# Closing the write order on the buffer that receives the Wvu high part in the last token tile, and moving the output scale factors from the Vector engine to the Pool engine

A Trainium2 kernel in raw Bass, reviewed for correctness before it was run.

## The reference

~~~python
import numpy as np
import jax
import jax.numpy as jnp
def _softmax(x, axis=-1):
    return jax.nn.softmax(x, axis=axis)
def _gelu(x):
    return jax.nn.gelu(x, approximate=True)
def _silu(x):
    return jax.nn.silu(x)
def _sigmoid(x):
    return jax.nn.sigmoid(x)
def _layernorm(x, axis=-1, eps=1e-05):
    m = jnp.mean(x, axis=axis, keepdims=True)
    v = jnp.var(x, axis=axis, keepdims=True)
    return (x - m) / jnp.sqrt(v + eps)
def _scatter_add(tgt, idx, src, axis=0):
    return tgt.at[idx].add(src)
def _segment_sum(src, seg, n):
    return jax.ops.segment_sum(src, seg, n)
kernel_name = 'mk_flamingo_gated_d1_seqx_r2_6e1307'
def setup_inputs(seed: int=0):
    np.random.seed(seed)
    _w = jnp.asarray
    def _rec_inputs():
        import jax
        import jax.numpy as jnp
        _rk = jax.random.key(seed)
        x = -7.109e-05 + 0.9999 * jax.random.normal(jax.random.fold_in(_rk, 1), (4, 1024, 2048), jnp.float32)
        _lenS = 1024 - jax.random.randint(jax.random.fold_in(_rk, 7), (4,), 0, max(1, 1024 // 4) + 1, jnp.int32)
        _lenS2 = 64 - jax.random.randint(jax.random.fold_in(_rk, 8), (4,), 0, max(1, 64 // 4) + 1, jnp.int32)
        _ctx_4096P = jax.random.normal(jax.random.fold_in(_rk, 11), (4, 16, 2048), jnp.float32)
        _ctx_4096c = jax.random.dirichlet(jax.random.fold_in(_rk, 511), 0.3 * jnp.ones((16,), jnp.float32), (4, 64))
        _ctx_4096t = jnp.einsum('bsk,bkd->bsd', _ctx_4096c, _ctx_4096P)
        _ctx_4096t = _ctx_4096t * jax.lax.rsqrt(jnp.mean(jnp.square(_ctx_4096t)) + 1e-12) * 0.953939
        ctx_4096 = -2.6191e-05 + 0.999952 * (_ctx_4096t + 0.3 * jax.random.normal(jax.random.fold_in(_rk, 611), (4, 64, 2048), jnp.float32))
        _g = jax.random.normal(jax.random.fold_in(_rk, 9001), (2, 1), jnp.float32)
        _g = jnp.sign(_g) * jnp.maximum(jnp.abs(_g), 1.0) + (_g == 0) * 1.0
        g_xattn = _g[0]
        g_ffn = _g[1]
        return (x, ctx_4096, g_xattn, g_ffn)
    x, ctx_4096, g_xattn, g_ffn = _rec_inputs()
    def _L0_xattn_setup():
        import jax, jax.numpy as jnp
        import numpy as np
        TEXT_DIM = 2048
        FEATURE_DIM = 2048
        def _xavier_uniform(key, shape):
            fan_in, fan_out = (shape[1], shape[0])
            limit = float(np.sqrt(6.0 / (fan_in + fan_out)))
            return jax.random.uniform(key, shape, jnp.float32, -limit, limit)
        key = jax.random.key(seed)
        k1, k2, k3, k4 = jax.random.split(key, 4)
        text = jax.random.normal(k1, (8, 1024, TEXT_DIM), jnp.float32)
        features = jax.random.normal(k2, (8, 288, FEATURE_DIM), jnp.float32)
        Wq = _xavier_uniform(k3, (FEATURE_DIM, TEXT_DIM))
        bq = jnp.zeros((FEATURE_DIM,), jnp.float32)
        Wk = _xavier_uniform(k4, (FEATURE_DIM, FEATURE_DIM))
        bk = jnp.zeros((FEATURE_DIM,), jnp.float32)
        return {'text': text, 'features': features, 'Wq': Wq, 'bq': bq, 'Wk': Wk, 'bk': bk}
    _L0_xattn_all = _L0_xattn_setup()
    _L0_xattn_in = {k: v for k, v in _L0_xattn_all.items() if k in ('Wq', 'bq', 'Wk', 'bk')}
    del _L0_xattn_all
    def _L0_ffn_setup():
        import jax, jax.numpy as jnp
        import numpy as np
        HID, BOT, RDIM, NSLOT, K, VB = (2048, 64, 48, 512, 8, 128)
        TAU_LOW, TAU_HIGH, EARLY_EXIT = (0.5, 2.0, 0.05)
        def _uncertainty(h, Wu1, bu1, Wu2, bu2):
            var = jnp.var(h, axis=-1)
            log_var = jnp.log1p(var)
            norm_var = log_var / (jnp.mean(log_var) + 1e-06)
            learned = (jax.nn.gelu(h @ Wu1.T + bu1) @ Wu2.T + bu2)[..., 0]
            return jnp.clip(norm_var * 0.5 + jax.nn.sigmoid(learned) * 2.5, 0.0, 5.0)
        key = jax.random.key(seed)
        ks = jax.random.split(key, 12)
        B, S = (2, 1024)
        return {'hidden_states': jax.random.normal(ks[0], (B, S, HID), dtype=jnp.float32), 'Wq': jax.random.normal(ks[1], (BOT, HID), dtype=jnp.float32) / np.sqrt(HID), 'Wr': jax.random.normal(ks[2], (RDIM, BOT), dtype=jnp.float32) / np.sqrt(BOT), 'aux_keys': jax.random.normal(ks[3], (NSLOT, BOT), dtype=jnp.float32) * 0.01, 'aux_values': jax.random.normal(ks[4], (NSLOT, HID), dtype=jnp.float32) * 0.02, 'Wvd': jax.random.normal(ks[5], (VB, HID), dtype=jnp.float32) * 0.1 / np.sqrt(HID), 'Wvu': jax.random.normal(ks[6], (HID, VB), dtype=jnp.float32) * 0.1 / np.sqrt(VB), 'Wu1': jax.random.normal(ks[7], (HID // 4, HID), dtype=jnp.float32) / np.sqrt(HID), 'bu1': jnp.zeros((HID // 4,), dtype=jnp.float32), 'Wu2': jax.random.normal(ks[8], (1, HID // 4), dtype=jnp.float32) * 0.01, 'bu2': jnp.zeros((1,), dtype=jnp.float32), 'gate_w1': jnp.float32(0.5), 'gate_bias': jnp.float32(-1.0), 'log_rel': jnp.zeros((NSLOT,), dtype=jnp.float32)}
    _L0_ffn_all = _L0_ffn_setup()
    _L0_ffn_in = {k: v for k, v in _L0_ffn_all.items() if k in ('Wq', 'Wr', 'aux_keys', 'aux_values', 'Wvd', 'Wvu', 'Wu1', 'bu1', 'Wu2', 'bu2', 'gate_w1', 'gate_bias', 'log_rel')}
    del _L0_ffn_all
    return {'x': x, 'ctx_4096': ctx_4096, 'g_xattn': g_xattn, 'g_ffn': g_ffn, 'L0_xattn_Wq': _L0_xattn_in['Wq'], 'L0_xattn_bq': _L0_xattn_in['bq'], 'L0_xattn_Wk': _L0_xattn_in['Wk'], 'L0_xattn_bk': _L0_xattn_in['bk'], 'L0_ffn_Wq': _L0_ffn_in['Wq'], 'L0_ffn_Wr': _L0_ffn_in['Wr'], 'L0_ffn_aux_keys': _L0_ffn_in['aux_keys'], 'L0_ffn_aux_values': _L0_ffn_in['aux_values'], 'L0_ffn_Wvd': _L0_ffn_in['Wvd'], 'L0_ffn_Wvu': _L0_ffn_in['Wvu'], 'L0_ffn_Wu1': _L0_ffn_in['Wu1'], 'L0_ffn_bu1': _L0_ffn_in['bu1'], 'L0_ffn_Wu2': _L0_ffn_in['Wu2'], 'L0_ffn_bu2': _L0_ffn_in['bu2'], 'L0_ffn_gate_w1': _L0_ffn_in['gate_w1'], 'L0_ffn_gate_bias': _L0_ffn_in['gate_bias'], 'L0_ffn_log_rel': _L0_ffn_in['log_rel']}
def reference(x, ctx_4096, g_xattn, g_ffn, L0_xattn_Wq, L0_xattn_bq, L0_xattn_Wk, L0_xattn_bk, L0_ffn_Wq, L0_ffn_Wr, L0_ffn_aux_keys, L0_ffn_aux_values, L0_ffn_Wvd, L0_ffn_Wvu, L0_ffn_Wu1, L0_ffn_bu1, L0_ffn_Wu2, L0_ffn_bu2, L0_ffn_gate_w1, L0_ffn_gate_bias, L0_ffn_log_rel):
    import jax
    import jax.numpy as jnp
    def _L0_xattn_ref(text, features, Wq, bq, Wk, bk):
        import jax, jax.numpy as jnp
        import numpy as np
        TEXT_DIM = 2048
        FEATURE_DIM = 2048
        def _xavier_uniform(key, shape):
            fan_in, fan_out = (shape[1], shape[0])
            limit = float(np.sqrt(6.0 / (fan_in + fan_out)))
            return jax.random.uniform(key, shape, jnp.float32, -limit, limit)
        Q = jnp.einsum('btx,dx->btd', text, Wq) + bq
        K = jnp.einsum('bpx,dx->bpd', features, Wk) + bk
        scale = 1.0 / jnp.sqrt(jnp.asarray(K.shape[-1], K.dtype))
        scores = jnp.einsum('btd,bpd->btp', Q, K) * scale
        attn = jax.nn.softmax(scores, axis=-1)
        attended = jnp.einsum('btp,bpd->btd', attn, features)
        return attended
    def _L0_ffn_ref(hidden_states, Wq, Wr, aux_keys, aux_values, Wvd, Wvu, Wu1, bu1, Wu2, bu2, gate_w1, gate_bias, log_rel):
        import jax, jax.numpy as jnp
        import numpy as np
        HID, BOT, RDIM, NSLOT, K, VB = (2048, 64, 48, 512, 8, 128)
        TAU_LOW, TAU_HIGH, EARLY_EXIT = (0.5, 2.0, 0.05)
        def _uncertainty(h, Wu1, bu1, Wu2, bu2):
            var = jnp.var(h, axis=-1)
            log_var = jnp.log1p(var)
            norm_var = log_var / (jnp.mean(log_var) + 1e-06)
            learned = (jax.nn.gelu(h @ Wu1.T + bu1) @ Wu2.T + bu2)[..., 0]
            return jnp.clip(norm_var * 0.5 + jax.nn.sigmoid(learned) * 2.5, 0.0, 5.0)
        query = hidden_states @ Wq.T
        rq = query @ Wr.T
        rk = aux_keys @ Wr.T
        router_scores = jnp.einsum('bsr,nr->bsn', rq, rk) / np.sqrt(RDIM) + log_rel
        top_scores, top_idx = jax.lax.top_k(router_scores, K)
        sel_keys = aux_keys[top_idx]
        attn = jnp.einsum('bsd,bskd->bsk', query, sel_keys) / np.sqrt(BOT) + log_rel[top_idx]
        w = jax.nn.softmax(attn, axis=-1)
        sel_vals = aux_values[top_idx]
        aux_out = jnp.einsum('bsk,bskh->bsh', w, sel_vals)
        aux_out = aux_out @ Wvd.T @ Wvu.T
        u = _uncertainty(hidden_states, Wu1, bu1, Wu2, bu2)
        u_norm = jnp.clip((u - TAU_LOW) / (TAU_HIGH - TAU_LOW), 0.0, 1.0)
        gate = jax.nn.sigmoid(gate_w1 * u_norm + gate_bias)
        gate = jnp.where(gate < EARLY_EXIT, 0.0, gate)
        return hidden_states + gate[..., None] * aux_out
    x = x + jnp.tanh(g_xattn[0]) * _L0_xattn_ref(_layernorm(x, axis=-1), ctx_4096, L0_xattn_Wq, L0_xattn_bq, L0_xattn_Wk, L0_xattn_bk)
    x = x + jnp.tanh(g_ffn[0]) * _L0_ffn_ref(_layernorm(x, axis=-1), L0_ffn_Wq, L0_ffn_Wr, L0_ffn_aux_keys, L0_ffn_aux_values, L0_ffn_Wvd, L0_ffn_Wvu, L0_ffn_Wu1, L0_ffn_bu1, L0_ffn_Wu2, L0_ffn_bu2, L0_ffn_gate_w1, L0_ffn_gate_bias, L0_ffn_log_rel)
    return x
_drawn_inputs = setup_inputs
def setup_inputs(seed=0):
    import zlib
    import numpy as np
    out = dict(_drawn_inputs(seed))
    spreads = {'L0_xattn_bq': (0.0, 0.313),
     'L0_xattn_bk': (0.0, 0.8),
     'L0_ffn_bu1': (0.0, 0.8),
     'L0_ffn_log_rel': (0.0, 0.8)}
    factors = {'L0_ffn_Wq': 8.0,
     'L0_ffn_Wr': 8.0,
     'L0_ffn_aux_keys': 8.0,
     'L0_ffn_aux_values': 8.0,
     'L0_ffn_Wvd': 8.0,
     'L0_ffn_Wvu': 8.0,
     'L0_ffn_Wu1': 8.0,
     'L0_ffn_Wu2': 8.0}
    for name, (base, spread) in spreads.items():
        noise = np.random.default_rng([zlib.crc32(name.encode()), seed]).standard_normal(out[name].shape)
        drawn = base * np.exp(spread * noise) if base else spread * noise
        out[name] = jnp.asarray(drawn.astype(out[name].dtype))
    for name, factor in factors.items():
        out[name] = (out[name] * factor).astype(out[name].dtype)
    return out
~~~

## The kernel before

This version failed with a data race:

~~~text
RaceCondition: Single-core race (core 0)
WRITE(wvu_part1) without proper synchronization with prior op WRITE(k_rows3) which is Activation instruction #621, but this WRITE is only synchronized with Activation instructions through #617.
Prior Instruction I-3698 : ACT Activation wait:S[tk_mean]>=32 out=[dt.float32@k_rows3_set:[[2048, 128], [1, 2048]], dt.float32@tk_row_squares1_set:[[1, 128], [1, 1]]] in=[dt.float32@k_rows3_set:[[2048, 128], [1, 2048]], dt.float32@tk_mean_var1_set:[[2, 128], [1, 1]], -1, 0] func=ActivationFunctionType.Square  update:S[tk_squares]++1
Current Instruction I-3700 : ACT Activation wait:S[k_wvu_in]>=16 out=[dt.float32r@wvu_part1_set:[[2048, 128], [1, 2048]]] in=[dt.float32@wvu_part0_set:[[2048, 128], [1, 2048]], 0, 1, 0] func=ActivationFunctionType.Copy  update:S[k_wvu_hi]++1
~~~

Parts that the change does not touch are left out, as marked.

~~~python
from contextlib import ExitStack
import concourse.bass as bass
from concourse import mybir
P = 128
D = 2048
KC = D // P
BATCH, SEQ, NCTX = 4, 1024, 64
TILES = BATCH * SEQ // P
PAIRS = TILES // 2
CR = BATCH * NCTX
HU = 512
BOT, RDIM, NSLOT, VB, TOPK = 64, 48, 512, 128, 8
QN = 512
QUADS, LANES = 4, 32
WQ_RING = 4
GROUPS = KC // 4
UA = 128
UB = HU - UA
QC = 2 * NCTX
BW = QC + BOT + UA
CWN = NCTX + BOT + HU
FFN_RING = 4
OUT_RING = 8
W_SLOTS = 3
CTX_PARTS = 4
EPS = 1e-5
TAU_LOW, TAU_HIGH, EARLY_EXIT = 0.5, 2.0, 0.05
ATT_SCALE = 1.0 / float(D) ** 0.5
OUT_OF_RANGE = -1.0e30
PICKED = 1.0e30
ALU = mybir.AluOpType
ACT = mybir.ActivationFunctionType
AX = mybir.AxisListType
# ... lines 34 to 47 left out
class Memory:
    def __init__(self, nc, ctx, tag):
        self.nc, self.ctx, self.tag = nc, ctx, tag
    def sb(self, name, shape, dt=F32):
        return self.ctx.enter_context(self.nc.sbuf_tensor(f"{self.tag}_{name}", shape, dt))
    def ps(self, name, shape=(P, QN), dt=F32):
        return self.ctx.enter_context(self.nc.psum_tensor(f"{self.tag}_{name}", list(shape), dt))
    def sem(self, name):
        return self.ctx.enter_context(self.nc.semaphore(f"{self.tag}_{name}"))
# ... lines 57 to 62 left out
def keys_stage(nc, io, scr, keep, m, mem):
# ... lines 64 to 85 left out
    C = 2 * GROUPS
    def load(sp, n, u):
        sp.dma_start(rows[u][:], wk[bass.ds(n, 1)].rearrange("o p d -> p (o d)")).then_inc(rows_in[u], 16)
    def sync(sp):
# ... lines 90 to 95 left out
        sp.dma_start(raw[KC:2 * KC, :], io["bq"].rearrange("(c p) -> c p", p=P)).then_inc(small_in, 16)
        for dst, src in (("tgx", "g_xattn"), ("tgf", "g_ffn"), ("w1", "gate_w1"), ("gb", "gate_bias"),
                         ("bu2", "bu2")):
            sp.dma_start(keep[dst][:], io[src].broadcast_to([P, 1])).then_inc(small_in, 16)
# ... lines 100 to 174 left out
    def scalar(act, first_sum):
# ... lines 176 to 186 left out
        act.wait_ge(small_in, 16 * 7)
        act.activation(keep["tgx"][:], keep["tgx"][:], ACT.Tanh).then_inc(gates_ready, 1)
        act.activation(keep["tgf"][:], keep["tgf"][:], ACT.Tanh).then_inc(gates_ready, 1)
        with act.Fori(0, KC // 2 - 1) as j:
            for u in range(2):
# ... lines 192 to 198 left out
    def vector(dve):
# ... lines 200 to 205 left out
        def add_bias(n, u):
            dve.wait_ge(product, n + 1)
            dve.tensor_scalar(kf[u][:], kp[u][:, 0:CR], bias[:, bass.ds(n, 1)], None,
                              ALU.add).then_inc(biased, 1)
            dve.drain()
            dve.scalar_tensor_tensor(dot[:], kf[u][:], bias[:, bass.ds(KC + n, 1)], dot[:],
                                     ALU.mult, ALU.add).then_inc(dot_done, 1)
# ... lines 213 to 226 left out
        for r in range(2):
            for k in range(4):
                dve.bn_stats(stats[r][:, k, :], crow[r][:, k * QN:(k + 1) * QN])
            dve.drain()
            dve.bn_aggr(mv[r][:], stats[r][:])
            dve.drain()
            dve.tensor_scalar(diag[r][:], ident[:], mv[r][:, 0:1], None, ALU.mult).then_inc(diag_done, 1)
        body(0)
# ... lines 235 to 237 left out
        dve.tensor_scalar(keep["mu_scaled"][:].rearrange("p b n -> p (b n)"), ps_mu[:, 0:CR],
                          keep["tgx"][:, 0:1], None, ALU.mult).then_inc(keep["mu_done"], 1)
        with dve.Fori(1, KC // 2 - 1) as j:
            body(j)
        body(KC // 2 - 1, last=True)
    def vector_bias(dve):
        dve.wait_ge(product, KC)
        dve.tensor_scalar(kf[1][:], kp[1][:, 0:CR], bias[:, KC - 1:KC], None, ALU.add).then_inc(biased, 1)
        dve.drain()
        dve.scalar_tensor_tensor(dot[:], kf[1][:], bias[:, 2 * KC - 1:2 * KC], dot[:],
                                 ALU.mult, ALU.add).then_inc(dot_done, 1)
# ... lines 249 to 274 left out
def score_weights_stage(nc, io, scr, keep, m, keys):
# ... lines 276 to 283 left out
    QUARTERS = [slice(4 * h, 4 * h + 4) for h in range(4)]
    CENTRING = (6, 7, 8, 9)
# ... lines 286 to 299 left out
    def gpsimd(pool):
        keys["gpsimd"](pool)
        mean = keep["mu_all"][:].unsqueeze(1).broadcast_to([P, KC, CR])
        pool.wait_ge(keep["mu_done"], 2)
        for k in range(8):
            own = slice(2 * k, 2 * k + 2)
            pool.tensor_tensor(cent[:, own, :], f32(ctxT[0][:, own, :]), mean[:, own, :],
                               ALU.subtract).then_inc(shifted, 1)
        for k in range(8):
# ... lines 309 to 409 left out
MT_STORED = 2 * 16 * KC // 4
VALUES = (1, 4)
WVU = 3
QUERY, HIDDEN = 6, 7
# ... lines 414 to 445 left out
def ffn_stage(nc, io, scr, keep, m, keys, weights):
# ... lines 447 to 470 left out
    LAST = len(jobs) - 1
# ... lines 472 to 628 left out
    def vector(dve):
        def centre(n):
# ... lines 631 to 633 left out
            dve.tensor_scalar(nmean, own["sums"][0:r, n:n + 1], -1.0 / D, None, ALU.mult)
            dve.drain()
            dve.tensor_scalar(mine, mine, nmean, None, ALU.add).then_inc(centred, 1)
        dve.memset(q2s[BOT:BOT + 2, :].bitcast(F32), 1.0)
# ... lines 638 to 727 left out
def prepare_and_token_block(nc, io, scr, keep, keys, weights):
    with ExitStack() as ctx:
# ... lines 730 to 761 left out
        psR, psS, psM = banks[5:8]
        tgx = keep["tgx"]
        gram_ps, wide_ps = keep["ps_gram"], keep["ps_wide"]
        spare_z = keep["z"][:].rearrange("p t v -> p (t v)")[:, TILES * VB - 4 * CWN:TILES * VB]
# ... lines 766 to 768 left out
        S = {n: m.sem(n) for n in (
            "gram_scaled", "cw_padded", "cw_scaled", "cw_high", "cw_low", "cw_stored", "cw_in", "joined", "turned", "x_hi",
            "x_lo", "b_sum", "c_sum",
            "row_sum", "mean", "squares", "rstd1", "neg_scores", "exp", "att", "att_turned", "att_hi", "att_lo",
            "var1", "rstd2", "query", "q_turned", "q_hi", "q_lo", "hidden", "routed", "slots",
            "slot_exp", "w_turned", "w_out", "z_sum", "z_out", "square", "inner", "tanh", "hw", "learned",
            "kept_att", "kept_stats", "poly", "cov_sum", "half_bias", "ready", "logged", "log_summed", "all_summed", "unit",
            "squashed", "gated")}
        tgf, names = keep["tgf"], ("ve", "ratio", "one_plus", "flat", "dist", "log", "th", "u", "gate",
                                    "scaled")
        mean, var, rstd, learned = (keep["stats"][:, :, k] for k in range(4))
        v = {n: hw[:, k * TILES:(k + 1) * TILES] for k, n in enumerate(names)}
        total, rowsum, half_bu2 = (hw[:, len(names) * TILES + k:len(names) * TILES + k + 1] for k in range(3))
# ... lines 782 to 784 left out
        G = GROUPS
# ... lines 786 to 790 left out
        def load_tile(sp, t):
            sp.wait_ge(S["turned"], G * t)
            load_blocks(sp, io, keep, t)
            sp.wait_ge(S["squares"], t)
            load_rows(sp, io, keep, t)
        @block.sync
# ... lines 797 to 954 left out
            for u in range(2):
                tile(2 + u, u, j=1)
            with pe.Fori(2, PAIRS - 1) as j:
                for u in range(2):
                    tile(2 * j + u, u, j=j)
            tile(TILES - 2, 0, j=PAIRS - 1)
            last_tile(TILES - 1, 1)
        @block.scalar
        def _(act):
            def x_hi(t, u, g):
                act.wait_ge(S["turned"], G * t + g + 1)
                act.activation(xT[u][0][:, 4 * g:4 * g + 4, :], bank[g % 2][:].rearrange("p (k n) -> p k n", k=4),
                               ACT.Copy).then_inc(S["x_hi"], 1)
            def soft(t):
                act.wait_ge(S["neg_scores"], t + 1)
                act.activation(e1, neg_s, ACT.Exp, bias=neg_max[:, 0:1], scale=-1.0,
                               accum_out=esum[:]).then_inc(S["exp"], 1)
            def late_square(t):
                act.wait_ge(S["hidden"], t + 1)
                act.activation(act1, hid, ACT.Square).then_inc(S["square"], 1)
            def late_q_hi(t):
                act.wait_ge(S["q_turned"], t + 1)
                past(act, S["routed"], t)
                act.activation(qS[:], q_turned_ps, ACT.Copy)
                act.activation(q2s[0:BOT, :], q_turned_ps[0:BOT, :], ACT.Copy).then_inc(S["q_hi"], 1)
            def att_hi(t):
                act.wait_ge(S["att_turned"], t + 1)
                act.activation(attS[:], att_turned_ps, ACT.Copy).then_inc(S["att_hi"], 1)
            def late_exp(t):
                act.wait_ge(S["slots"], t + 1)
                act.activation(ws, ws, ACT.Exp, bias=wneg[:, 0:1], accum_out=wsum[:]).then_inc(S["slot_exp"], 1)
            def late_w_out(t):
                act.wait_ge(S["w_turned"], t + 1)
                past(act, S["z_sum"], t)
                act.activation(wT, psR[:], ACT.Copy).then_inc(S["w_out"], 1)
            def late_tanh(t):
                act.wait_ge(S["inner"], t + 1)
                act.activation(act1, act1, ACT.Tanh, scale=0.7978845608028654).then_inc(S["tanh"], 1)
            def row_sum(t, u):
                act.wait_ge(keep["plain_in"], 16 * t + 16)
                act.activation(plain[:], plain[:], ACT.Copy, accum_out=rsum[u][:]).then_inc(S["row_sum"], 1)
            def squares(t, u):
                act.wait_ge(S["mean"], t + 1)
                act.activation(plain[:], plain[:], ACT.Square, bias=mv[u][:, 0:1], scale=-1.0,
                               accum_out=rsq[u][:]).then_inc(S["squares"], 1)
            def tile(t, u, late=True, late_z_too=True, last=False, first=False):
                if last:
                    act.wait_ge(keep["wvu_in"], 16)
                    act.activation(keep["wvu_out"][0], f32(keep["wvu_out"][1]), ACT.Copy).then_inc(keep["wvu_hi"], 1)
                if late_z_too:
                    late_w_out(t - 2)
                if late:
                    late_square(t - 1)
                if late:
                    late_q_hi(t - 1)
                if first:
                    soft(t)
                if not last:
                    x_hi(t + 1, 1 - u, 0)
                    x_hi(t + 1, 1 - u, 1)
                if not first:
                    soft(t)
                if not last:
                    x_hi(t + 1, 1 - u, 2)
                    x_hi(t + 1, 1 - u, 3)
                    row_sum(t + 1, 1 - u)
                if late:
                    late_tanh(t - 1)
                att_hi(t)
                if late:
                    late_exp(t - 1)
                if not last:
                    squares(t + 1, 1 - u)
            def context_hi(r):
                act.wait_ge(S["cw_scaled"], r + 1)
                act.activation(cw_hi[r], cw[r], ACT.Copy).then_inc(S["cw_high"], 1)
            weights["scalar"](act)
            ffn_scalar(act)
            row_sum(0, 0)
            squares(0, 0)
            context_hi(0)
            act.wait_ge(keep["cw_product"], 2)
            for g in range(G):
                x_hi(0, 0, g)
            context_hi(1)
            tile(0, 0, late=False, late_z_too=False, first=True)
            tile(1, 1, late_z_too=False)
            for u in range(2):
                tile(2 + u, u)
            with act.Fori(2, PAIRS - 1) as j:
                for u in range(2):
                    tile(2 * j + u, u)
            tile(TILES - 2, 0)
            tile(TILES - 1, 1, last=True)
            t = TILES - 1
            late_w_out(t - 1)
            late_q_hi(t)
            act.wait_ge(S["ready"], 1)
            act.activation(v["log"], v["one_plus"], ACT.Ln).then_inc(S["logged"], 1)
            context_high(act, keep, keep["ctx_hi"], 0)
            late_exp(t)
            late_square(t)
            late_w_out(t)
            late_tanh(t)
            act.wait_ge(S["half_bias"], 1)
            act.wait_ge(S["learned"], TILES)
            act.activation(v["th"], learned, ACT.Tanh, bias=half_bu2, scale=0.5).then_inc(S["unit"], 1)
            act.wait_ge(S["squashed"], 1)
            act.activation(v["gate"], v["u"], ACT.Tanh, scale=0.5).then_inc(S["gated"], 1)
        @block.gpsimd
        def _(pool):
            def power(out, in_, tmp):
                pool.tensor_tensor(tmp, in_, keep["eps"][:], ALU.add)
                pool.drain()
                return pool.tensor_tensor(out, tmp, keep["minus_half"][:], ALU.pow)
            def first_mean(t, u):
                pool.wait_ge(S["row_sum"], t + 1)
                pool.tensor_tensor(mv[u][:, 0:1], rsum[u][:], keep["inv_d"][:], ALU.mult).then_inc(S["mean"], 1)
            def first_rstd(t, u):
                pool.wait_ge(S["squares"], t + 1)
                pool.tensor_tensor(mv[u][:, 1:2], rsq[u][:], keep["inv_d"][:], ALU.mult)
                pool.drain()
                power(rstd1[u][:], mv[u][:, 1:2], ve1[:]).then_inc(S["rstd1"], 1)
            def late(t, u):
                pool.drain()
                pool.wait_ge(S["var1"], t + 1)
                power(st2[u][:, 2:3], st2[u][:, 1:2], ve[:]).then_inc(S["rstd2"], 1)
                pool.wait_ge(S["hidden"], t + 1)
                if not (isinstance(t, int) and t == 0):
                    pool.wait_ge(S["learned"], t)
                pool.tensor_tensor(hw, hid, keep["wu2"][:], ALU.mult).then_inc(S["hw"], 1)
                pool.wait_ge(S["poly"], t + 1)
                pool.tensor_tensor(act1, act1, hid, ALU.mult).then_inc(S["inner"], 1)
            def late_keep(t, u):
                pool.wait_ge(S["learned"], t + 1)
                pool.tensor_copy(keep["stats"][:, bass.ds(t, 1), :].rearrange("p o n -> p (o n)"),
                                 st2[u][:]).then_inc(S["kept_stats"], 1)
            def keep_att(t, u):
                pool.wait_ge(S["att"], t + 1)
                pool.tensor_copy(keep["att"][:, bass.ds(t, 1), :].rearrange("p o n -> p (o n)"),
                                 att2[u][:, 0:NCTX]).then_inc(S["kept_att"], 1)
            weights["gpsimd"](pool)
            pool.memset(keep["minus_half"][:], -0.5)
            pool.drain()
            pool.memset(keep["inv_d"][:], 1.0 / D)
            pool.drain()
            pool.memset(f32(cw2[NCTX:P, :]), 0.0).then_inc(S["cw_padded"], 1)
            pool.drain()
            pool.memset(keep["eps"][:], EPS).then_inc(S["kept_stats"], 1)
            pool.drain()
            def tile(t, u, late_too=True, last=False):
                if late_too:
                    late(t - 1, 1 - u)
                keep_att(t, u)
                if not last:
                    first_mean(t + 1, 1 - u)
                if late_too:
                    late_keep(t - 1, 1 - u)
                if not last:
                    first_rstd(t + 1, 1 - u)
            first_mean(0, 0)
            first_rstd(0, 0)
            tile(0, 0, late_too=False)
            tile(1, 1)
            for u in range(2):
                tile(2 + u, u)
            with pool.Fori(2, PAIRS - 1) as j:
                for u in range(2):
                    tile(2 * j + u, u)
            tile(TILES - 2, 0)
            tile(TILES - 1, 1, last=True)
            t, u = TILES - 1, 1
            pool.drain()
            pool.wait_ge(S["var1"], t + 1)
            power(st2[u][:, 2:3], st2[u][:, 1:2], ve[:]).then_inc(S["rstd2"], 1)
            pool.drain()
            pool.wait_ge(S["query"], t + 1)
            pool.tensor_copy(keep["stats"][:, t, 0:3], st2[u][:, 0:3]).then_inc(S["kept_stats"], 1)
            pool.wait_ge(S["hidden"], t + 1)
            pool.tensor_tensor(hw, hid, keep["wu2"][:], ALU.mult).then_inc(S["hw"], 1)
        @block.vector
        def _(dve):
            def turn_x(t, g):
                dve.transpose(bank[g % 2][:].rearrange("p (c k j) -> p c k j", c=4, j=LANES),
                              blocks[:].rearrange("p (k i c) -> p c k i", k=P // LANES, c=KC)[:, 4 * g:4 * g + 4]
                              ).then_inc(S["turned"], 1)
            def turn_ready(t):
                dve.wait_ge(keep["blocks_in"], 16 * QUADS * (t + 1))
            def x_lo(t, u, g):
                dve.wait_ge(S["x_hi"], G * t + g + 1)
                dve.tensor_tensor(xT[u][1][:, 4 * g:4 * g + 4, :], bank[g % 2][:].rearrange("p (k n) -> p k n", k=4),
                                  f32(xT[u][0][:, 4 * g:4 * g + 4, :]), ALU.subtract).then_inc(S["x_lo"], 1)
            def soft_scores(t, u, batch):
                dve.wait_ge(S["rstd1"], t + 1)
                dve.tensor_scalar(nscale[:], rstd1[u][:], -ATT_SCALE, None, ALU.mult)
                dve.tensor_copy(mvk[u][:], mv[u][:])
                dve.drain()
                dve.wait_ge(S["b_sum"], t + 1)
                dve.scalar_tensor_tensor(neg_s, psB[u][:, 0:NCTX], nscale[:, 0:1], at(keep["bq_rows"], batch),
                                         ALU.mult, ALU.subtract)
                dve.drain()
                dve.tensor_reduce(neg_max[:], neg_s, AX.X, ALU.min).then_inc(S["neg_scores"], 1)
            def soft_att(t, u, first):
                dve.wait_ge(S["exp"], t + 1)
                dve.reciprocal(einv[:], esum[:])
                dve.drain()
                if not first:
                    dve.wait_ge(S["kept_att"], t - 1)
                dve.tensor_scalar(att2[u][:, 0:NCTX], e1, einv[:, 0:1], None, ALU.mult)
                dve.tensor_scalar(att2[u][:, NCTX:2 * NCTX], e1, einv[:, 0:1], None,
                                  ALU.mult).then_inc(S["att"], 1)
            def att_lo(t):
                dve.wait_ge(S["att_hi"], t + 1)
                dve.tensor_tensor(attS[NCTX:P, :], att_turned_ps[NCTX:P, :], f32(attS[NCTX:P, :]),
                                  ALU.subtract).then_inc(S["att_lo"], 1)
            def late_stats(t, u, batch, first, last=False):
                if last:
                    dve.wait_ge(S["cov_sum"], 1)
                else:
                    dve.wait_ge(S["c_sum"], t + 1)
                if not first:
                    dve.wait_ge(S["kept_stats"], t)
                dve.tensor_tensor_reduce(junk, psB[u][:, NCTX:2 * NCTX], att2[u][:, 0:NCTX],
                                         keep["cov_scale"][:, 0:1], mvk[u][:, 1:2],
                                         ALU.mult, ALU.add, st2[u][:, 1:2]).then_inc(S["var1"], 1)
                dve.scalar_tensor_tensor(junk2, att2[u][:, 0:NCTX], 1.0, at(keep["mu_scaled"], batch),
                                         ALU.mult, ALU.mult, accum_out=shift[:])
                dve.drain()
                dve.tensor_tensor(st2[u][:, 0:1], shift[:], mvk[u][:, 0:1], ALU.add)
            def late_scale(t, u):
# ... lines 1185 to 1203 left out
            def last_learned(t):
                dve.drain()
                dve.tensor_tensor(act1, act1, hid, ALU.mult).then_inc(S["inner"], 1)
                total_of_all()
# ... lines 1208 to 1210 left out
                                         accum_out=keep["stats"][:, t, 3:4]).then_inc(S["learned"], 1)
            def late_q_lo(t):
                dve.wait_ge(S["q_hi"], t + 1)
                dve.tensor_tensor(qS[BOT:P, :], q_turned_ps[BOT:P, :], f32(qS[BOT:P, :]),
                                  ALU.subtract).then_inc(S["q_lo"], 1)
            def late_poly(t):
                dve.wait_ge(S["square"], t + 1)
                dve.tensor_scalar(act1, act1, 0.044715, 1.0, ALU.mult, ALU.add).then_inc(S["poly"], 1)
            def late_slots(t):
                dve.wait_ge(S["routed"], t + 1)
                dve.memset(wmax[:], OUT_OF_RANGE)
                dve.max(top8[:], psR[:])
                dve.drain()
                dve.match_replace(picked, top8[:], psR[:], PICKED)
                dve.drain()
                dve.tensor_scalar(picked, picked, PICKED, OUT_OF_RANGE, ALU.is_lt, ALU.mult)
                dve.drain()
                dve.tensor_tensor_reduce(ws, psS[:], picked, 1.0, -3.0e38, ALU.add, ALU.max, wmax[:])
                dve.drain()
                dve.tensor_scalar(wneg[:], wmax[:], -1.0, None, ALU.mult).then_inc(S["slots"], 1)
            def late_learned(t, u):
                dve.wait_ge(S["tanh"], t + 1)
                dve.wait_ge(S["hw"], t + 1)
                dve.scalar_tensor_tensor(act1, act1, 1.0, hw, ALU.add, ALU.mult,
                                         accum_out=st2[u][:, 3:4]).then_inc(S["learned"], 1)
            def late_z(t):
                late_z_scale(t)
                late_z_out(t)
            def late_z_scale(t):
                dve.wait_ge(S["slot_exp"], t + 1)
                dve.reciprocal(winv[:], wsum[:])
                dve.drain()
            def late_z_out(t):
                dve.wait_ge(S["z_sum"], t + 1)
                dve.tensor_scalar(keep["z"][:, bass.ds(t, 1), :].rearrange("p o n -> p (o n)"), z_ps,
                                  winv[:, 0:1], None, ALU.mult).then_inc(S["z_out"], 1)
            def op(f, *args, **kw):
                ins = f(*args, **kw)
                dve.drain()
                return ins
            def gates_begin():
                dve.wait_ge(S["kept_stats"], TILES + 1)
                dve.tensor_scalar(half_bu2, keep["bu2"][:], 0.5, None, ALU.mult).then_inc(S["half_bias"], 1)
                op(dve.tensor_scalar, v["ve"], var, EPS, None, ALU.add)
                op(dve.reciprocal, v["ve"], v["ve"])
                op(dve.tensor_tensor, v["ratio"], v["ve"], var, ALU.mult)
                dve.tensor_scalar(v["one_plus"], v["ratio"], 1.0, None, ALU.add).then_inc(S["ready"], 1)
            def scales():
                op(dve.tensor_scalar, v["scaled"], rstd, tgf[:, 0:1], None, ALU.mult)
                dve.tensor_scalar(keep["f_x"][:], v["scaled"], 1.0, None, ALU.add)
                op(dve.tensor_tensor, v["scaled"], v["scaled"], mean, ALU.mult)
                dve.tensor_scalar(keep["f_0"][:], v["scaled"], -1.0, None, ALU.mult)
                op(dve.tensor_scalar, keep["f_att"][:], keep["f_x"][:], tgx[:, 0:1], None, ALU.mult)
            def gates_ratio():
                dve.drain()
                op(dve.tensor_scalar, v["dist"], v["one_plus"], 1.0, None, ALU.subtract)
                op(dve.tensor_scalar, v["flat"], v["dist"], 0.0, None, ALU.is_equal)
                op(dve.tensor_tensor, v["dist"], v["dist"], v["flat"], ALU.add)
                op(dve.reciprocal, v["dist"], v["dist"])
                op(dve.tensor_tensor, v["ratio"], v["ratio"], v["dist"], ALU.mult)
            def gates_log():
                dve.wait_ge(S["logged"], 1)
                op(dve.tensor_tensor, v["log"], v["log"], v["flat"], ALU.add)
                op(dve.tensor_tensor, v["log"], v["log"], v["ratio"], ALU.mult)
                dve.tensor_reduce(rowsum, v["log"], AX.X, ALU.add).then_inc(S["log_summed"], 1)
            def total_of_all():
                dve.wait_ge(S["all_summed"], 1)
                op(dve.tensor_scalar, total, ps_total[:, 0:1], 1.0 / (TILES * P), 1.0e-6, ALU.mult, ALU.add)
                op(dve.reciprocal, total, total)
                dve.tensor_scalar(v["log"], v["log"], total, 0.5, ALU.mult, ALU.mult)
            def gates(t):
                dve.wait_ge(S["unit"], 1)
                op(dve.tensor_scalar, v["u"], v["th"], 1.25, 1.25, ALU.mult, ALU.add)
                op(dve.tensor_tensor, v["u"], v["u"], v["log"], ALU.add)
                op(dve.tensor_scalar, v["u"], v["u"], 0.0, 5.0, ALU.max, ALU.min)
                op(dve.tensor_scalar, v["u"], v["u"], -TAU_LOW, 1.0 / (TAU_HIGH - TAU_LOW), ALU.add, ALU.mult)
                op(dve.tensor_scalar, v["u"], v["u"], 0.0, 1.0, ALU.max, ALU.min)
                dve.tensor_scalar(v["u"], v["u"], keep["w1"][:, 0:1], keep["gb"][:, 0:1], ALU.mult,
                                  ALU.add).then_inc(S["squashed"], 1)
                late_z(t)
                dve.wait_ge(S["gated"], 1)
                op(dve.tensor_scalar, v["gate"], v["gate"], 0.5, 0.5, ALU.mult, ALU.add)
                op(dve.tensor_scalar, v["u"], v["gate"], EARLY_EXIT, None, ALU.is_ge)
                op(dve.tensor_tensor, v["gate"], v["gate"], v["u"], ALU.mult)
                dve.tensor_scalar(keep["f_z"][:], v["gate"], tgf[:, 0:1], None, ALU.mult)
            def tile(t, u, j, late=True, late_z_too=True, last=False, first=False, second=False):
                if late:
                    late_stats(t - 1, 1 - u, (j if u else j - 1) // 4, second)
                    late_scale(t - 1, 1 - u)
                if not (last or first):
                    turn_ready(t + 1)
                    turn_x(t + 1, 0)
                    turn_x(t + 1, 1)
                if late:
                    late_q_lo(t - 1)
                    late_poly(t - 1)
                if not (last or first):
                    x_lo(t + 1, 1 - u, 0)
                    x_lo(t + 1, 1 - u, 1)
                soft_scores(t, u, j // 4)
# ... lines 1311 to 1319 left out
                if first:
                    x_lo(t + 1, 1 - u, 0)
                    x_lo(t + 1, 1 - u, 1)
                    dve.drain()
                    turn_x(t + 1, 2)
                if not last:
# ... lines 1326 to 1334 left out
            def gram_scale(r):
                dve.wait_ge(keep["gram_done"], r + 1)
                dve.tensor_scalar(cw[r][:, NCTX:CWN - UB], gram_ps[r][:, CR:CR + BOT + UA], tgx[:, 0:1], None,
                                  ALU.mult)
                for k in range(2):
                    own = slice(k * NCTX, (k + 1) * NCTX)
                    ins = dve.tensor_scalar(cw[r][own, 0:NCTX], gram_ps[r][own, r * P + k * NCTX:r * P + (k + 1) * NCTX],
                                            tgx[own, 0:1], 0.5,
                                            ALU.mult, ALU.mult)
                ins.then_inc(S["gram_scaled"], 1)
            def context_scale(r):
                dve.wait_ge(keep["cw_product"], r + 1)
                dve.tensor_scalar(cw[r][:, CWN - UB:CWN], wide_ps[r][:, 0:UB], tgx[:, 0:1], None,
                                  ALU.mult).then_inc(S["cw_scaled"], 1)
            def context_lo(r):
# ... lines 1350 to 1352 left out
            ffn_vector(dve)
            dve.tensor_scalar(keep["cov_scale"][:], keep["tgx"][:], 2.0 / D, None, ALU.mult)
            gram_scale(0)
            gram_scale(1)
            turn_ready(0)
            dve.drain()
            turn_x(0, 0)
            turn_x(0, 1)
            context_scale(0)
            context_lo(0)
            dve.wait_ge(keep["cw_product"], 2)
            for g in range(G):
                x_lo(0, 0, g)
                if g < 2:
                    dve.drain()
                    turn_x(0, g + 2)
            context_scale(1)
            context_lo(1)
            tile(0, 0, 0, late=False, late_z_too=False, first=True)
            tile(1, 1, 0, late_z_too=False, second=True)
            for u in range(2):
                tile(2 + u, u, 1)
            with dve.Fori(2, PAIRS - 1) as j:
                for u in range(2):
                    tile(2 * j + u, u, j)
            tile(TILES - 2, 0, PAIRS - 1)
            t, u = TILES - 1, 1
            late_stats(t - 1, 1 - u, BATCH - 1, False)
            late_scale(t - 1, 1 - u)
            dve.wait_ge(keep["wvu_hi"], 1)
            dve.tensor_tensor(keep["wvu_out"][1], f32(keep["wvu_out"][1]), f32(keep["wvu_out"][0]),
                              ALU.subtract).then_inc(keep["wvu_lo"], 1)
            late_q_lo(t - 1)
            late_poly(t - 1)
            soft_scores(t, u, BATCH - 1)
            soft_att(t, u, False)
            late_z(t - 2)
            late_slots(t - 1)
            att_lo(t)
            late_learned(t - 1, 1 - u)
            late_stats(t, u, BATCH - 1, False, last=True)
            last_query(t, u)
            gates_begin()
            late_q_lo(t)
            late_z_scale(t - 1)
            gates_ratio()
            late_slots(t)
            last_hidden(t, u)
            late_z_out(t - 1)
            gates_log()
            late_poly(t)
            last_learned(t)
            scales()
            gates(t)
def output_block(nc, io, scr, keep):
    with ExitStack() as ctx:
        m = Memory(nc, ctx, "ob")
        ident = keep["ident"]
        (ctx1, ctx2), wvu = keep["ctx_out"], keep["wvu_out"]
        RING = OUT_RING
        x = keep["out_x"]
        az = [m.sb(f"att_z{u}", [P, 2 * P]) for u in range(2)]
        azT = [keep["Z"][u][:, 0:2 * P] for u in range(2)]
        zl = [keep["Z"][u][:, 2 * P:3 * P] for u in range(2)]
        turn_ps = [m.ps(f"turned{u}") for u in range(2)]
        po = [m.ps(f"out{n}") for n in range(4)]
        x_in = keep["out_x_in"]
        stored = [m.sem(f"stored{s}") for s in range(RING)]
        S = {n: m.sem(n) for n in ("scaled", "turned", "hi", "lo", "affine", "summed", "added")}
        block = ctx.enter_context(nc.Block())
        xout = io["out"].rearrange("(t p) d -> t p d", p=P)
        PER_BATCH = TILES // BATCH
        @block.sync
        def _(sp):
            for s in range(2 * W_SLOTS, RING):
                load_x(sp, io, x, x_in, s, s)
            for t in range(RING, TILES):
                b, k = divmod(t, PER_BATCH)
                if k == PER_BATCH - 1 and b + 1 < BATCH:
                    sp.wait_ge(S["summed"], 4 * PER_BATCH * b)
                    load_ctx(sp, scr, keep, b + 1)
                sp.wait_ge(stored[t % RING], 32 * (t // RING))
                load_x(sp, io, x, x_in, t, t % RING)
        @block.tensor
        def _(pe):
            def turn(t, u):
                pe.wait_ge(S["scaled"], t + 1)
                pe.transpose(turn_ps[u][:, 0:P], az[u][:, 0:P], ident[:])
                pe.transpose(turn_ps[u][:, P:2 * P], az[u][:, P:2 * P], ident[:]).then_inc(S["turned"], 1)
            def chunk(t, u, n, b):
                if t % PER_BATCH == 0:
                    pe.wait_ge(keep["ctx_lo"], CTX_PARTS * b + n + 1)
                if t > 0:
                    pe.wait_ge(S["added"], 4 * t + n - 3)
                cols = slice(n * QN, (n + 1) * QN)
                pe.matmul(po[n][:], azT[u][:, 0:P], ctx1[:, b % 2, cols], start=True, stop=False)
                pe.matmul(po[n][:], azT[u][:, 0:P], ctx2[:, b % 2, cols], start=False, stop=False)
                split_product(pe, po[n][:], (azT[u][:, P:2 * P], zl[u]), (wvu[0][:, cols], wvu[1][:, cols]),
                              False, True).then_inc(S["summed"], 1)
            pe.wait_ge(keep["wvu_lo"], 1)
# ... lines 1453 to 1461 left out
        def _(act):
# ... lines 1463 to 1465 left out
            def affine(t, s):
                act.wait_ge(x_in[s], 16 * (t // RING) + 16)
                act.activation(x[s][:], x[s][:], ACT.Identity, bias=keep["f_0"][:, t:t + 1],
                               scale=keep["f_x"][:, t:t + 1]).then_inc(S["affine"], 1)
            def store(t, s, half):
                cols = slice(half * D // 2, (half + 1) * D // 2)
# ... lines 1472 to 1488 left out
        def _(dve):
            def scale(t, u):
                f_att, f_z = keep["f_att"][:, t:t + 1], keep["f_z"][:, t:t + 1]
                for half in range(2):
                    dve.tensor_scalar(az[u][:, half * NCTX:(half + 1) * NCTX], keep["att"][:, t, :], f_att, None,
                                      ALU.mult)
                dve.tensor_scalar(az[u][:, P:2 * P], keep["z"][:, t, :], f_z, None, ALU.mult).then_inc(S["scaled"], 1)
            def lo(t, u):
                dve.wait_ge(S["hi"], t + 1)
# ... lines 1498 to 1535 left out
def gated_cross_attention_and_memory(nc, io):
    scr = {
        "mt": nc.dram_tensor("scratch_mt", [2, D, CR], F32).ap(),
        "cent": nc.dram_tensor("scratch_centred", [2, D, CR], F32).ap(),
        "b": nc.dram_tensor("scratch_b", [2, P, KC, BATCH, 2, NCTX], F32).ap(),
        "cw": nc.dram_tensor("scratch_cw", [2, CR, CWN], F32).ap(),
        "ctx": nc.dram_tensor("scratch_ctx", [CR, D], F32).ap(),
        "wvu": nc.dram_tensor("scratch_wvu", [P, D], F32).ap(),
    }
    with ExitStack() as outer:
# ... lines 1546 to 1559 left out
        keep["ctxT"] = [z[:].rearrange("p (c n) -> p c n", n=CR) for z in keep["Z"]]
        for n in ("tgx", "tgf", "w1", "gb", "bu2", "minus_half", "inv_d", "eps", "cov_scale"):
            keep[n] = m.sb(n, [P, 1])
        for n in ("f_x", "f_0", "f_att", "f_z"):
            keep[n] = m.sb(n, [P, TILES])
        for n in ("ctx_hi", "ctx_lo", "ctx_stored", "cent_out", "b_in", "wvu_in", "wvu_hi", "wvu_lo",
# ... lines 1566 to 1588 left out
        with ExitStack() as second:
# ... lines 1590 to 1597 left out
            W = keep["weights"] = [m.sb(f"weights{i}", [P, KC * (BW + UB)], F32R) for i in range(2)]
# ... lines 1599 to 1612 left out
_INS = {"x": "x", "ctx_4096": "ctx", "g_xattn": "g_xattn", "g_ffn": "g_ffn", "L0_xattn_Wq": "Wq",
# ... lines 1614 to 1618 left out
_SHAPES = {"x": (BATCH * SEQ, D), "ctx": (CR, D), "g_xattn": (1, 1), "g_ffn": (1, 1), "bu2": (1, 1),
           "gate_w1": (1, 1), "gate_bias": (1, 1), "wu2": (HU,)}
def kernel(**inputs):
# ... lines 1622 to 1627 left out
    for name, short in _INS.items():
# ... lines 1629 to 1632 left out
        io[short] = nc.dram_tensor(f"in_{short}_dram", a.shape, _mybir.dt.from_np(a.dtype), kind="ExternalInput").ap()
    io["out"] = nc.dram_tensor("out_0_dram", (BATCH * SEQ, D), F32, kind="ExternalOutput").ap()
# ... lines 1635 to 1638 left out
~~~

## The change

The last token tile copies the high part of Wvu into memory that held the row buffer `plain`. The change makes ScalarE wait for the completion of its own last `squares` pass before that copy. The per-row factors `f_x`, `f_0` and `f_att` depend only on mean and rstd, so they move from the end of VectorE's tail to Pool. Pool computes them right after storing the last statistics, which shortens the serial tail before the output block.

~~~diff
--- before.py
+++ after.py
@@ -998,8 +998,9 @@
                 act.activation(plain[:], plain[:], ACT.Square, bias=mv[u][:, 0:1], scale=-1.0,
                                accum_out=rsq[u][:]).then_inc(S["squares"], 1)
             def tile(t, u, late=True, late_z_too=True, last=False, first=False):
                 if last:
+                    act.wait_ge(S["squares"], t + 1)
                     act.wait_ge(keep["wvu_in"], 16)
                     act.activation(keep["wvu_out"][0], f32(keep["wvu_out"][1]), ACT.Copy).then_inc(keep["wvu_hi"], 1)
                 if late_z_too:
                     late_w_out(t - 2)
@@ -1092,8 +1093,16 @@
             def keep_att(t, u):
                 pool.wait_ge(S["att"], t + 1)
                 pool.tensor_copy(keep["att"][:, bass.ds(t, 1), :].rearrange("p o n -> p (o n)"),
                                  att2[u][:, 0:NCTX]).then_inc(S["kept_att"], 1)
+            def scales():
+                pool.tensor_scalar(v["scaled"], rstd, tgf[:, 0:1], None, ALU.mult)
+                pool.drain()
+                pool.tensor_scalar(keep["f_x"][:], v["scaled"], 1.0, None, ALU.add)
+                pool.tensor_tensor(v["scaled"], v["scaled"], mean, ALU.mult)
+                pool.drain()
+                pool.tensor_scalar(keep["f_0"][:], v["scaled"], -1.0, None, ALU.mult)
+                pool.tensor_scalar(keep["f_att"][:], keep["f_x"][:], tgx[:, 0:1], None, ALU.mult)
             weights["gpsimd"](pool)
             pool.memset(keep["minus_half"][:], -0.5)
             pool.drain()
             pool.memset(keep["inv_d"][:], 1.0 / D)
@@ -1129,8 +1138,10 @@
             power(st2[u][:, 2:3], st2[u][:, 1:2], ve[:]).then_inc(S["rstd2"], 1)
             pool.drain()
             pool.wait_ge(S["query"], t + 1)
             pool.tensor_copy(keep["stats"][:, t, 0:3], st2[u][:, 0:3]).then_inc(S["kept_stats"], 1)
+            pool.drain()
+            scales()
             pool.wait_ge(S["hidden"], t + 1)
             pool.tensor_tensor(hw, hid, keep["wu2"][:], ALU.mult).then_inc(S["hw"], 1)
         @block.vector
         def _(dve):
@@ -1254,14 +1265,8 @@
                 op(dve.tensor_scalar, v["ve"], var, EPS, None, ALU.add)
                 op(dve.reciprocal, v["ve"], v["ve"])
                 op(dve.tensor_tensor, v["ratio"], v["ve"], var, ALU.mult)
                 dve.tensor_scalar(v["one_plus"], v["ratio"], 1.0, None, ALU.add).then_inc(S["ready"], 1)
-            def scales():
-                op(dve.tensor_scalar, v["scaled"], rstd, tgf[:, 0:1], None, ALU.mult)
-                dve.tensor_scalar(keep["f_x"][:], v["scaled"], 1.0, None, ALU.add)
-                op(dve.tensor_tensor, v["scaled"], v["scaled"], mean, ALU.mult)
-                dve.tensor_scalar(keep["f_0"][:], v["scaled"], -1.0, None, ALU.mult)
-                op(dve.tensor_scalar, keep["f_att"][:], keep["f_x"][:], tgx[:, 0:1], None, ALU.mult)
             def gates_ratio():
                 dve.drain()
                 op(dve.tensor_scalar, v["dist"], v["one_plus"], 1.0, None, ALU.subtract)
                 op(dve.tensor_scalar, v["flat"], v["dist"], 0.0, None, ALU.is_equal)
@@ -1401,9 +1406,8 @@
             late_z_out(t - 1)
             gates_log()
             late_poly(t)
             last_learned(t)
-            scales()
             gates(t)
 def output_block(nc, io, scr, keep):
     with ExitStack() as ctx:
         m = Memory(nc, ctx, "ob")
~~~

## The check

The check is the build for the chip, then a run in the instruction-level simulator with its race detector on. The run must end, and the outputs must be finite and agree with the reference within bounds. The ways it can end:

A. it passes
B. a data race: two accesses to the same memory (SBUF, PSUM or DRAM) that nothing orders, a PSUM bank conflict among them
C. a semaphore race: a wait that different increments can meet, or an increment or clear that is not ordered with a wait and can change what the wait sees
D. deadlock or hang: instructions wait on each other for ever, whether the build finds the cycle, the simulator stops, or the run times out
E. NaN or inf turns up in an output or on the way
F. wrong values: finite, but they differ from the reference by more than the check allows
G. a read of memory that was never written or still holds another tile's data, or an access out of bounds
H. the build refuses the kernel: no space, an operand or instruction that the hardware rules do not allow, or a check of the builder such as low-precision accumulation
I. the chip stops the program with an error

## The review, before the run

**The reported race.** `wvu_part1` shares memory with `k_rows3`, which is `plain`. Its last writer is `squares(TILES-1, 1)`, called from `tile(TILES-2, 0)`.
- `squares(0, 0)` plus one call in each of tiles 0 to 30 makes 32 increments.
- The new `act.wait_ge(S["squares"], t + 1)` with t = 31 waits for exactly 32, so it means that last write has completed.
- The increment comes earlier in ScalarE's own stream and needs only `mean` from Pool, so there is no deadlock.
- `row_sum(31)` and the row DMA precede that `squares`, so they are covered too.

**Wvu low part.** VectorE waits `wvu_hi >= 1` before it rewrites part 0, and PE waits `wvu_lo >= 1`. The chain is complete.

**Inputs of `scales()` on Pool.**
- `stats` columns 0 and 2 are written by Pool itself: `late_keep` for tiles 0 to 30, then the last `tensor_copy`. The new `pool.drain()` follows.
- Column 3 of tile 31 is written by VectorE, and `scales` does not read it.
- `tgx` and `tgf` come from ScalarE's early Tanh. Pool has since waited on `S["squares"]`, incremented by far later ScalarE instructions, so the order holds.

**Inside `scales()`.** `scaled` is drained before `f_x` and before the in-place multiply. The drain after that multiply covers both `f_0` (reads `scaled`) and `f_att` (reads `f_x`). Reading `scaled` for `f_x` and then overwriting it is a same-engine write after read. The removed VectorE version had the same pattern.

**Readers of the factors.** All Pool writes precede `pool.tensor_tensor(hw, ...).then_inc(S["hw"], 1)`.
- VectorE's last `learned` step needs that `hw` product, which orders the later `f_att` read.
- ScalarE waits `S["learned"] >= TILES`, which orders `f_x` and `f_0` for `affine`.
- The order therefore does not rest on the block boundary alone.

**What the removed drains used to cover.** `total_of_all` ends with an undrained write of `v["log"]`, and the old `scales()` drains followed it. Now `gates` first waits on `unit`, which follows `learned`, which follows that write. A drained `tensor_scalar` also runs before `v["log"]` is read.

**Counts.** `kept_stats` gets 1 (eps) + 31 + 1 = 33 = `TILES + 1`. The change does not alter it. Pool runs `scales` before waiting on `hidden`, and VectorE's path to `hidden` needs nothing from `scales`.

**Least trusted place: the scratch `v["scaled"]`.** It is `hw[:, 288:320]`, and Pool now writes it much earlier than VectorE did.
- If this is the per-tile `hw`, the read for tile 30 is closed by `pool.wait_ge(S["learned"], t + 1)` in `late_keep(30)`. Pool's later product is in the same stream, after the factors are formed.
- In that case, though, the full 512-column product would overwrite `half_bu2`, and it would overwrite `v["log"]` and `v["ratio"]` while `gates_log` uses them. That conflict would already exist in the old order.
- The interleaved tail makes sense only if the gate scratch is separate storage, and the lines that would settle it are not shown.
- If it is separate, `gates_begin` already uses that buffer right after `last_query`. Pool's `query` wait, which by its use follows the VectorE write of `st2`, gives it the same ordering.

**Legality.** `pool.tensor_scalar` with a [P,1] scalar is new in the visible Pool code, which elsewhere uses `tensor_tensor` with constant tiles. All operands are in SBUF, so the Trainium skill's PSUM page, which bars GpSimd from PSUM, is not breached. A refusal at build is possible but unlikely.

**Numerics and bounds.** The formulas and [P, 32] shapes are the same, in fp32 with strided inputs, and every element is initialised.

Chances: A 0.66, B 0.15, C 0.02, D 0.02, E 0.01, F 0.05, G 0.02, H 0.06, I 0.01.

Forecast: A

## The result

The version failed with a data race.

~~~text
RaceCondition: Single-core race (core 0)
WRITE(k_rows0) without proper synchronization with prior op READ(k_rows0) which is Pool instruction #354, but this WRITE is only synchronized with Pool instructions through #353.
Prior Instruction I-4009 :  PL TensorScalarPtr out=[dt.float32@k_f_0_set:[[32, 128], [1, 32]]] in=[dt.float32@k_rows0_set+1312:[[2048, 128], [1, 32]], -1] op0=AluOpType.mult reverse0=False op1=AluOpType.bypass reverse1=False apply_transpose=False is_tensor_scalar_addr=False is_scalar_tensor_tensor=False is_tensor_tensor_scan=False negate_second_output=False 
Current Instruction I-4012 :  PL TensorTensor wait:S[tk_hidden]>=32 out=[dt.float32@k_rows0_set+1024:[[2048, 128], [1, 512]]] in=[dt.float32@k_rows0_set:[[2048, 128], [1, 512]], dt.float32@c_wu2_set:[[512, 128], [1, 512]]] op=AluOpType.mult  update:S[tk_hw]++1
~~~

## The repair

A later version passed the same check. Against the failing version:

~~~diff
--- before.py
+++ after.py
@@ -771,20 +771,21 @@
             "x_lo", "b_sum", "c_sum",
             "row_sum", "mean", "squares", "rstd1", "neg_scores", "exp", "att", "att_turned", "att_hi", "att_lo",
             "var1", "rstd2", "query", "q_turned", "q_hi", "q_lo", "hidden", "routed", "slots",
             "slot_exp", "w_turned", "w_out", "z_sum", "z_out", "square", "inner", "tanh", "hw", "learned",
             "kept_att", "kept_stats", "poly", "cov_sum", "half_bias", "ready", "logged", "log_summed", "all_summed", "unit",
             "squashed", "gated")}
         tgf, names = keep["tgf"], ("ve", "ratio", "one_plus", "flat", "dist", "log", "th", "u", "gate",
                                     "scaled")
         mean, var, rstd, learned = (keep["stats"][:, :, k] for k in range(4))
-        v = {n: hw[:, k * TILES:(k + 1) * TILES] for k, n in enumerate(names)}
-        total, rowsum, half_bu2 = (hw[:, len(names) * TILES + k:len(names) * TILES + k + 1] for k in range(3))
+        small = rest[:, 3 * P + 4 * NCTX:]
+        v = {n: small[:, k * TILES:(k + 1) * TILES] for k, n in enumerate(names)}
+        total, rowsum, half_bu2 = (small[:, len(names) * TILES + k:len(names) * TILES + k + 1] for k in range(3))
         ps_total = psA
         b_in = keep["b_in"]
         block = ctx.enter_context(nc.Block())
         G = GROUPS
         def load_batch_cw(sp, b):
             for half in range(2):
                 sp.dma_start(f32(cw1[half * NCTX:(half + 1) * NCTX, :]),
                              scr["cw"][0, bass.ds(b * NCTX, NCTX), :]).then_inc(S["cw_in"], 16)
             sp.dma_start(f32(cw2[0:NCTX, :]), scr["cw"][1, bass.ds(b * NCTX, NCTX), :]).then_inc(S["cw_in"], 16)
~~~

## Why

**The overlap.** The gate scratch `v` is cut out of `hw`:

- `v = {n: hw[:, k * TILES:(k + 1) * TILES] for k, n in enumerate(names)}`

`scaled` is entry 9 of `names`, so `v["scaled"]` is columns 288 to 319 of `hw`. The tool places `hw` at `k_rows0_set+1024`, 512 wide, and the read at `k_rows0_set+1312`, 32 wide. Since 1024 + 288 = 1312, the scratch lies inside the product's output.

**The events on Pool.** After the last statistics copy, Pool runs the moved `scales()`.

1. `pool.tensor_tensor(v["scaled"], v["scaled"], mean, ALU.mult)` is followed by `pool.drain()`.
2. `pool.tensor_scalar(keep["f_0"][:], v["scaled"], -1.0, None, ALU.mult)` reads the scratch. This is I-4009, Pool instruction #354.
3. The `f_att` instruction follows, with no drain.
4. `pool.wait_ge(S["hidden"], t + 1)` with t = 31 is the `wait:S[tk_hidden]>=32` in the message.
5. `pool.tensor_tensor(hw, hid, keep["wu2"][:], ALU.mult)` writes all 512 columns. This is I-4012.

The last drain stands before the `f_0` read, which agrees with "through #353". The wait on `hidden` says nothing about Pool's own `f_0` read. The detector therefore finds no order between the read and the write.

In the version before, `scales()` ran on VectorE after `last_learned`, so Pool had no scratch read just before this product.

**A larger overlap that the change did not create.** `half_bu2` is column 322 of `hw`.

- VectorE writes it in `gates_begin`, before `last_learned`. ScalarE reads it after `act.wait_ge(S["learned"], TILES)`.
- The last product must stay alive until the last `learned` reduction reads it. That line is left out, but `late_learned` reads `hw`.
- Both values therefore need column 322 at the same time, whatever the order of their writers.

The same lines stand in the version before. Both failing runs reported other pairs, so neither run shows this conflict.

**The repair.** `small = rest[:, 3 * P + 4 * NCTX:]` and the two lines that rebuild `v`, `total`, `rowsum` and `half_bu2` from `small` move the scratch out of `hw`. `rest` is not shown, but the passing check fits an `f_0` read and a product that no longer share bytes, so the pair needs no order. This cures the cause, and it ends the `half_bu2` overlap as well. No other line differs.

A `pool.drain()` after `scales()` should remove this message, but it would leave the larger overlap in place. It was not run.

**Not involved.** `act.wait_ge(S["squares"], t + 1)` is unrelated to this failure. The repaired version keeps it and passes, and the old `wvu_part1` pair is not the one reported here.

**Not settled.** The definitions of `hw` and `rest` are left out. The detector did not report the undrained in-place write of `v["scaled"]` after the `f_x` read; that pair uses the same 32 columns in read and write, but nothing shown says why it was accepted.

## On a chip

For the reported Pool pair the Trainium skill's GPSIMD page points to no harm but gives no measurement: it says a core starts its next instruction once it has finished its share of the one before, the stale data it measures is on partitions that another core wrote, and here each core reads and then overwrites its own partitions. The wider sharing of `hw` with the gate scratch would do harm, because `half_bu2` and the last product need the same column at once. That rests on the code, with the last reduction's line left out, and no run shows it.

## The review in hindsight

The review found the right place, `v["scaled"]` inside `hw`, and gave B its second-highest chance.

The step that went wrong is "Pool's later product is in the same stream, after the factors are formed." It took program order on one engine for an order the detector accepts. The printed failure of the version before already contradicted that: its two writes were both ScalarE instructions, and the detector still demanded synchronisation. Looking for a drain between the `f_0` read and the product would have shown there is none.

The second step was "The interleaved tail makes sense only if the gate scratch is separate storage." That assumed a correct design in order to dismiss a conflict the review had itself just spelled out. The definition of `hw` is left out, but the line building `v` and the Pool product use the same name in the same function, and nothing visible rebinds it. The 512-column product against columns 0 to 322 of scratch was therefore a visible overlap.

The checks of the `squares` count, the `kept_stats` count of 33 and the inputs of `scales()` agree with this run and with the repaired version's pass.

## What to carry to other kernels

When work moves to another engine, list every scratch slice it uses by base buffer and column range, and compare that with what the new engine writes next. Program order on one engine did not satisfy the detector for the pair reported in either failing run: where a later write overlaps an earlier access, look for a drain or a completed semaphore between them, or for separate storage. If two values that share bytes of one buffer must be alive at the same time, move one elsewhere, because ordering cannot save both.
